# A change to a kernel

A Trainium2 kernel in raw Bass. Each change is traced through the code before it is run; then its result is given, and at the end why.

## The inputs

The reference program's inputs, by name, type and shape:

~~~text
x: float32 [4, 512, 512]
ctx_1024: float32 [4, 512, 256]
L0_attn_w_atten: float32 [1536, 512]
L0_attn_w_proj: float32 [512, 512]
L0_xattn_Wq: float32 [128, 256]
L0_xattn_bq: float32 [128]
L0_xattn_Wk: float32 [128, 256]
L0_xattn_bk: float32 [128]
L0_ffn_W_router: float32 [512, 8]
L0_ffn_We_gate: float32 [8, 512, 352]
L0_ffn_We_up: float32 [8, 512, 352]
L0_ffn_We_down: float32 [8, 352, 512]
L0_ffn_Ws_gate: float32 [512, 704]
L0_ffn_Ws_up: float32 [512, 704]
L0_ffn_Ws_down: float32 [704, 512]
~~~

## The kernel

This version passes the check below. Parts that the changes do not touch are left out, as marked.

~~~python
from contextlib import ExitStack
import numpy as np
import concourse.bass as bass
from concourse import mybir
P = 128
F32 = mybir.dt.float32
F32R = mybir.dt.float32r
I32 = mybir.dt.int32
ALU = mybir.AluOpType
ACT = mybir.ActivationFunctionType
AX_X = mybir.AxisListType.X
BATCHES, TOKENS, DIM = 4, 512, 512
CTX = 256
HEADS, HDIM = 16, 32
EXPERTS, EDIM = 8, 352
# ... lines 16 to 18 left out
TILES = BATCHES * TT
CC = DIM // P
GROUPS = HEADS * HDIM // P
GH = P // HDIM
STEPS = GROUPS * TT
# ... lines 24 to 27 left out
SLOT_COLS = ROUTED_TILES + 2
GU_SIZE, D_SIZE = SLOTS * 2 * DIM * EDIM, SLOTS * EDIM * DIM
EXP_LAG, INVERT_LAG, TURN_LAG, WEIGH_LAG = 1, 2, 3, 4
HCHUNKS = [(f * P, min(P, EDIM - f * P)) for f in range((EDIM + P - 1) // P)]
NF = len(HCHUNKS)
EPS = 1e-5
SCALE = float(HDIM) ** -0.5
MASKED = -1e30
LOWEST = -3e38
PLACES = STEPS * GH
FFN_PLACE = BATCHES * PLACES + 4
QUERIES, KEYS = (-1, -1, 1, 1), (3, 5, 7, 7)
# ... lines 40 to 46 stand in the diff
SAME_VALUE_COPIES = (13, 16, 24, 26)
# ... lines 48 to 61 stand in the diff
    energy=(12, 13, 15, 16), energy_max=(12, 13, 15, 16), energy_exp=(14, 15, 16, 21), energy_divide=(15, 18, 21, 25),
    attention_turn=(32, 34, 34, 35), attention_copy=(33, 34, 35, 35),
    second_stats=(23, 31, 31, 32), second_variance=(33,), second_scale=(36, 37, 40, 41), second_turn=(40, 41, 42, 43),
# ... lines 65 to 71 stand in the diff
    project=((16, 16, 17, 17), (18, 18, 19, 19), (20, 20, 21, 21), (22, 22, 23, 23)), add_projected=(18, 20, 22, 24),
    second_stats=(19, 21, 23, 25), second_variance=(26,), attention_turn=(25, 26, 27, 27), attention_copy=(25, 26, 27, 28),
# ... lines 74 to 80 stand in the diff
            return stack.enter_context(nc.sbuf_tensor(name, shape, dt))
        def sem(name):
            return stack.enter_context(nc.semaphore(name))
        def under(name, shape, dt=F32):
            with ExitStack() as at:
                return at.enter_context(nc.sbuf_tensor(name, shape, dt))
        with ExitStack() as low:
            xnT_low = low.enter_context(nc.sbuf_tensor("xnT_low", [P, CC, TOKENS], F32R))
            wqk_high = [low.enter_context(nc.sbuf_tensor(f"wqk_high{g}", [P, CC, 2 * P], F32R)) for g in range(GROUPS)]
        acc = sb("acc", [P, TILES, DIM])
        ident = sb("ident", [P, P])
# ... lines 92 to 100 left out
        def sb(name, shape, dt=F32):
            return attention.enter_context(nc.sbuf_tensor(name, shape, dt))
# ... lines 103 to 108 left out
        assert (2 + CC + 4) * TOKENS >= 2 * CC * EDIM + NF * DIM
# ... lines 110 to 140 left out
        bias_sb = sb("bias_sb", [P, 2])
        iota8 = sb("iota8", [P, TT, EXPERTS])
        power = sb("power", [P, TT])
        class Norm:
            def __init__(self, name):
                self.stats = sb(name + "_stats", [P, TT, 6])
# ... lines 147 to 160 left out
        silu_unused = sb("silu_unused", [P, 1])
# ... lines 162 to 171 left out
        RES = (BATCHES - 1) * TT
        def weight_pieces():
            values = [tuple(w[:, c:c + 2, :] for w in (wv_sb, wv_high, wv_low)) for c in (0, 2)]
# ... lines 175 to 187 left out
        def sb(name, shape, dt=F32):
            return stack.enter_context(nc.sbuf_tensor(name, shape, dt))
        gu_raw = sb("gu_raw", [P, 2 * CC, EDIM])
        d_raw = sb("d_raw", [P, NF, DIM])
        gu_hi, d_hi, gu_lo, d_lo = [], [], [], []
        def weight_slot(k):
            gu_hi.append(sb(f"gu_hi{k}", [P, 2 * CC, EDIM], F32R))
            d_hi.append(sb(f"d_hi{k}", [P, NF, DIM], F32R))
            gu_lo.append(sb(f"gu_lo{k}", [P, 2 * CC, EDIM], F32R))
            d_lo.append(sb(f"d_lo{k}", [P, NF, DIM], F32R))
        weight_slot(0)
        class Path:
            def __init__(self, name, xT_bank, buffers):
# ... lines 201 to 211 left out
                self.h_done = sem(name + "_h_done")
                self.hT_mm = sem(name + "_hT_mm")
# ... lines 214 to 216 left out
                self.y_out = sem(name + "_y_out")
        G_BANK, U_BANK, HT_BANK, Y_BANK, COUNT_BANK = 0, 1, 5, 3, 7
        shared = Path("shared", None, 2)
        sg = sb("sg", [P, EDIM])
        hidden = sb("hidden", [P, NF * P])
        h_hi = sb("h_hi", [P, NF, P], F32R)
        h_lo = sb("h_lo", [P, NF, P], F32R)
# ... lines 224 to 236 left out
        both = sb("both", [P, TILES, EXPERTS])
        tots = sb("tots", [P, TILES, EXPERTS])
        before = sb("before", [P, TILES + 1, EXPERTS])
# ... lines 240 to 252 left out
        ps = stack.enter_context(nc.psum_tensor("ps", [P, 8, 512], F32))
        S_BANK, T_BANK, O_BANK, QK_BANK, X_BANK = 0, 2, 4, 5, 6
        HALVES = (slice(0, TOKENS // 2), slice(TOKENS // 2, TOKENS))
# ... lines 256 to 265 left out
        def unit(G, i, half=0):
# ... lines 267 to 272 left out
        def first_bank(b, t):
            if b == 0:
                return X_BANK + t % 2
            return X_BANK if t % 2 == (b == 1) else QK_BANK
        def first_norm_places(b):
# ... lines 278 to 288 stand in the diff
        TABLE_PLACES = (36, 36, 37, 37, 38, 38, 39, 39)
        LAG, STORE_LAG = 2, 5
        def shared_step(place):
            return divmod(place - 1, 3)
        INVERSE_COLS = [slice(TOKENS - P, TOKENS)] * (TT - 1) + [slice(TOKENS - 2 * P, TOKENS - P)]
# ... lines 294 to 300 left out
        def group_start(G):
            b, g = divmod(G, GROUPS)
            return b * PLACES + (g - 1) * STEPS if g else (b - 1) * PLACES
        def units_at(place, early_at, first_at, at):
            return [(G, i) for G in range(1, ALL_GROUPS)
                    for i, when in enumerate(early_at[G] if G in early_at else at if G % GROUPS else first_at)
                    if group_start(G) + when == place]
        def chunks_at(place, start, at):
            return [c for c in range(CC) if max(0, start + at[c]) == place]
        def tiles_at(place, start, at):
            return [t for t, when in enumerate(at) if start + when == place]
        def cross_at(place):
            for p in range(BATCHES):
                since = place - (p + 1) * PLACES
# ... lines 315 to 392 left out
        cur_copied = sem("cur_copied")
        x_arrived = sem("x_arrived")
        y_stored = sem("y_stored")
        y_all = sem("y_all")
        y_cleared = sem("y_cleared")
# ... lines 398 to 403 stand in the diff
        W_LOADS = 5
        STACK = 2 * 3 * 16
        ROUTER_LINKS = 20
        def weight_chunks(gu, d):
            return ([gu[:, i:i + 2, :] for i in range(0, 2 * CC, 2)] +
                    [d[:, 0:NF - 1, :], d[0:HCHUNKS[-1][1], NF - 1, :]])
# ... lines 410 to 416 left out
        out_v = out.rearrange("(t p) d -> p t d", p=P)
# ... lines 418 to 424 left out
        def _(sp):
            def stack_high(G, i, half=0, cols=slice(0, TOKENS), done=stacked):
                sp.wait_ge(rope_high, unit(G, i, half) + 1)
                for j in ((0, 1), (0, 2))[i]:
                    sp.dma_start(stacks[G % 2][i][j * HDIM:(j + 1) * HDIM, :, cols].bitcast(F32),
                                 rope_b[i][:, cols]).then_inc(done, 16)
            def stack_low(G, i, half=0, cols=slice(0, TOKENS), done=stacked):
                j = (2, 1)[i]
                sp.wait_ge(rope_done, unit(G, i, half) + 1)
                sp.dma_start(stacks[G % 2][i][j * HDIM:(j + 1) * HDIM, :, cols].bitcast(F32),
                             rope_a[i][:, cols]).then_inc(done, 16)
# ... lines 436 to 444 left out
            def load_residual(p):
# ... lines 446 to 448 left out
                sp.dma_start(acc[:, RES:RES + TT, :], x_v[p]).then_inc(residual_loaded, 16)
# ... lines 450 to 453 left out
            def store_mixed(p):
                sp.wait_ge(xm_added, p * TT + TT)
                sp.dma_start(mixed_v[:, p * TT:(p + 1) * TT, :], acc[:, RES:RES + TT, :]).then_inc(mixed_stored, 16)
# ... lines 457 to 465 left out
            def load_weights(s):
                if not isinstance(s, int) or s:
                    sp.wait_ge(lo_made, s * WC)
                f0, fn = HCHUNKS[-1]
                sp.dma_start(gu_raw[:], gu_v[:, bass.ds(s * (2 * CC), 2 * CC), :]).then_inc(raw_loaded, 16)
                sp.dma_start(d_raw[:, 0:NF - 1, :], d_v[bass.ds(s * EDIM, (NF - 1) * P), :]
                             .rearrange("(f p) n -> p f n", p=P)).then_inc(raw_loaded, 16)
                sp.dma_start(d_raw[0:fn, NF - 1, :], d_v[bass.ds(s * EDIM + f0, fn), :]).then_inc(raw_loaded, 16)
# ... lines 474 to 489 left out
            for half, done in enumerate((stacked_first, stacked)):
                stack_high(0, 0, half, HALVES[half], done)
                stack_low(0, 0, half, HALVES[half], done)
# ... lines 493 to 499 left out
            RAW_X, RESIDUAL, LOAD_ACC = 8, 3, (BATCHES - 1) * PLACES + 48
            LAST_PROJECTION = (BATCHES - 1) * PLACES + 62
            FIRST_TOKENS = (BATCHES - 1) * PLACES + 56
            WEIGHTS_PLACE = group_start(ALL_GROUPS - 1) + ROPE_SUM[1]
            for place in range(FFN_PLACE):
                for G, i in units_at(place, OWN_SUM, FIRST_ROPE_SUM, ROPE_SUM):
                    stack_high(G, i)
                    stack_low(G, i)
                if place == group_start(1) + OWN_SUM[1][1]:
                    load_x(1)
                if place == group_start(2) + OWN_SUM[2][1]:
                    for dst, src in ((wq_sb[:], wqT.rearrange("(c p) n -> p c n", p=P)),
                                     (wk_sb[:], wkT.rearrange("(c p) n -> p c n", p=P)),
                                     (wr_sb[:], wr.rearrange("(c p) n -> p c n", p=P)),
                                     (bias_sb[:, 0:1], bq), (bias_sb[:, 1:2], bk)):
                        sp.dma_start(dst, src).then_inc(w_loaded, 16)
                    load_context(0)
                b, at = divmod(place, PLACES)
                if at == CROSS["energy"][-1] + 1 and 0 < b < BATCHES:
                    load_context(b)
                if at == RAW_X and 0 < b < BATCHES - 1:
                    load_x(b + 1)
                if at == RESIDUAL and 0 < b < BATCHES:
# ... lines 523 to 526 left out
                if place == LOAD_ACC:
# ... lines 528 to 530 left out
                    sp.dma_start(acc[:, 0:2 * TT, :], mixed_v[:, 0:2 * TT, :]).then_inc(acc_loaded, 16)
# ... lines 532 to 538 left out
                for p, since, when in cross_at(place):
                    if since in when["store_mixed"]:
                        store_mixed(p)
                    if since in when["store"]:
                        store_xn3(p)
                    if since in when["store_turned"]:
# ... lines 545 to 547 left out
            sp.dma_start(acc[:, 2 * TT:RES, :], mixed_v[:, 2 * TT:RES, :]).then_inc(acc_loaded, 16)
# ... lines 549 to 560 left out
            def store_tiles(e):
                lo, hi = block_range(sp, e)
                with sp.Fori(lo, hi) as j:
                    sp.wait_ge(routed.y_out, j + 2)
# ... lines 565 to 577 left out
            sp.wait_ge(y_stored, total * 16 + 16)
            sp.nop().then_inc(y_all, 1)
            for j in range(TILES + 3, 2 * TILES + STORE_LAG):
                if j < 2 * TILES:
                    load_tokens(j)
# ... lines 583 to 592 stand in the diff
            nc.gpsimd.memset(ident[:], 0.0).then_inc(zeroed, 1)
            nc.gpsimd.memset(power[:], -0.5).then_inc(zeroed, 1)
            pool.wait_ge(zeroed, 3)
            nc.gpsimd.affine_select(out=ident[:], in_=ident[:], compare_op=ALU.not_equal, fill=1.0, base=0,
                                    pattern=[[-1, P]], channel_multiplier=1).then_inc(consts, 1)
# ... lines 598 to 610 left out
            def times_sine(G, i, half=0, cols=slice(0, TOKENS)):
                low = rope_a[i][:, cols]
                pool.wait_ge(rope_raw, 2 * unit(G, i, half) + 1)
                nc.gpsimd.tensor_tensor(low, low, sin_sb[:, cols], ALU.mult).then_inc(rope_sine, 1)
            def low_of_sum(G, i, half=0, cols=slice(0, TOKENS)):
                low, high = rope_a[i][:, cols], rope_b[i][:, cols]
                pool.wait_ge(rope_high, unit(G, i, half) + 1)
                nc.gpsimd.tensor_tensor(low.bitcast(F32R), low, high, ALU.subtract).then_inc(rope_done, 1)
# ... lines 619 to 627 left out
            for half in range(2):
                times_sine(0, 0, half, HALVES[half])
                times_sine(0, 1, half, HALVES[half])
                low_of_sum(0, 0, half, HALVES[half])
                low_of_sum(0, 1, half, HALVES[half])
            for place in range(FFN_PLACE):
                for G, i in units_at(place, OWN_RAW, FIRST_ROPE_RAW, ROPE_RAW):
                    times_sine(G, i)
                for G, i in units_at(place, OWN_SUM, FIRST_ROPE_SUM, ROPE_SUM):
                    low_of_sum(G, i)
                if place // PLACES < BATCHES - 1 and place % PLACES in (LN1 if place // PLACES else FIRST_LN1)["variance"]:
                    root(norm1, place // PLACES + 1)
# ... lines 640 to 696 left out
        def _(act):
            def copy_turned(norm, k, t, dst, bank):
                act.wait_ge(norm.turned, k * TT + t + 1)
                nc.scalar.copy(dst, ps[:, bank, :].rearrange("p (c n) -> p c n", c=CC)).then_inc(norm.copied, 1)
# ... lines 701 to 704 left out
            def weight_high(k):
                raw, high, low = pieces[k]
                nc.scalar.copy(high, raw).then_inc(w_high, 1)
            def exponentials(n, h):
# ... lines 709 to 712 left out
                nc.scalar.activation(pr, pr, ACT.Exp, bias=nb[:, n % 2, h:h + 1], scale=SCALE,
                                     accum_out=sums[:, n % 2, h:h + 1]).then_inc(exp_done, 1)
            def copy_probsT(n, h):
# ... lines 716 to 719 left out
                nc.scalar.copy(probsT[n % 2][:, h, 0:w], ps[:, T_BANK + h % 2, 0:w]).then_inc(pT_done, 1)
            def copy_inverse(n):
# ... lines 722 to 725 left out
                nc.scalar.copy(inverseT[:, G % 2, i * P:(i + 1) * P], ps[:, T_BANK, INVERSE_COLS[i]])\
                    .then_inc(inverse_done, 1)
            def copy_values(b, t, bank):
# ... lines 729 to 731 left out
                nc.scalar.copy(value_tile(b, t), ps[:, bank, :].rearrange("p (g n) -> p g n", g=GROUPS)).then_inc(v_done, 1)
            def cross(place):
                for p, since, when in cross_at(place):
                    for i in tiles_at(since, 0, when["context_copy"]):
                        act.wait_ge(qk2_mm, 2 * p + 2)
                        nc.scalar.activation(ctx_sb[:, i, :], ps[:, X_BANK + 1 - i, :], ACT.Identity,
                                             bias=bias_sb[:, i:i + 1], scale=1.0).then_inc(qk2_done, 1)
                    for t in tiles_at(since, 0, when["energy_exp"]):
# ... lines 740 to 745 left out
                        nc.scalar.activation(xn[:, t, :], ps[:, X_BANK + t % 2, :], ACT.Exp, bias=a_nb[:, t:t + 1],
                                             scale=1.0, accum_out=a_sums[:, t:t + 1]).then_inc(e_exp, 1)
                    for t in tiles_at(since, 0, when["attention_copy"]):
                        act.wait_ge(aT_mm, p * TT + t + 1)
                        act.wait_ge(proj_mm, p * TT + TT)
                        nc.scalar.copy(attT[:, :, t * P:(t + 1) * P],
# ... lines 752 to 757 left out
                        copy_turned(norm2, p, t, xn_xT[:, t, :, :], second_bank(p, t))
                    for t in tiles_at(since, 0, when["third_copy"]):
                        copy_turned(norm3, p, t, xn_xT[:, t, :, :], X_BANK + t % 2)
                    if since in when["router_copy"]:
                        act.wait_ge(r_mm, p + 1)
# ... lines 763 to 769 stand in the diff
                src, dst = weight_chunks(gu_raw, d_raw)[i], weight_chunks(gu_hi[buf], d_hi[buf])[i]
                nc.scalar.copy(dst, src).then_inc(hi_made, 1)
            def attend(place):
                h = place % GH
                n = step_at(place, EXP_LAG)
                if n is not None:
# ... lines 776 to 784 left out
                for b in range(BATCHES):
                    for t in tiles_at(place, b * PLACES, value_places(b)[1]):
                        copy_values(b, t, QK_BANK if b else FIRST_VALUE_BANKS[t])
                for b in range(1, BATCHES):
                    for t in tiles_at(place, (b - 1) * PLACES, first_norm_places(b)["copy"]):
                        copy_first_turned(b, t)
                for k, at in enumerate(SPLIT_WEIGHTS):
                    if place == at:
                        weight_high(k)
                cross(place)
                if place in SPLIT_PLACES:
                    if place == SPLIT_PLACES[0]:
                        act.wait_ge(raw_loaded, RAW)
                        act.wait_ge(s_mm, (ALL_STEPS - TT) * GH)
                    high_part(0, 0, SPLIT_PLACES.index(place))
            def split(n, buf, parts):
                for i in parts:
                    high_part(n, buf, i)
            def turn(path, j):
# ... lines 804 to 810 left out
                nc.scalar.copy(path.xT_hi[buf][:], source.rearrange("p (c n) -> p c n", c=CC)).then_inc(path.xT_hi_done, 1)
            def silu(path, j):
                act.wait_ge(path.gu_mm, j + 1)
                nc.scalar.activation(sg[:], ps[:, G_BANK, 0:EDIM], ACT.Silu).then_inc(path.sg_done, 1)
            def hidden_high(path, j):
                act.wait_ge(path.hT_mm, j + 1)
                nc.scalar.copy(h_hi[:], ps[:, HT_BANK, 0:NF * P].rearrange("p (f n) -> p f n", f=NF))\
                    .then_inc(path.h_hi_done, 1)
            def put_routed(j):
                act.wait_ge(routed.y_mm, j + 1)
                act.wait_ge(y_stored, j * 16 + 16)
                nc.scalar.copy(y_sb[:], ps[:, Y_BANK, :]).then_inc(routed.y_out, 1)
            def stack_first_keys(half, done):
                cols = HALVES[half]
                act.wait_ge(rope_high, unit(0, 1, half) + 1)
                for j in (0, 2):
                    act.dma_start(stacks[0][1][j * HDIM:(j + 1) * HDIM, :, cols].bitcast(F32), rope_b[1][:, cols])\
                        .then_inc(done, 16)
                act.wait_ge(rope_done, unit(0, 1, half) + 1)
                act.dma_start(stacks[0][1][HDIM:2 * HDIM, :, cols].bitcast(F32), rope_a[1][:, cols]).then_inc(done, 16)
            for t in range(TT):
                copy_first_turned(0, t)
            for half, done in enumerate((stacked_first, stacked)):
                stack_first_keys(half, done)
            for place in range(FFN_PLACE):
                attend(place)
            turn(shared, 0)
            for place in range(SHARED_PLACES):
                for half in range(2):
                    attend(FFN_PLACE + 2 * place + half)
# ... lines 841 to 854 stand in the diff
                    high_part(1, 1, place - NEXT_SPLIT)
            hidden_high(shared, TILES - 1)
            act.wait_ge(slots_ready, 2)
            for e in range(EXPERTS):
                lo, hi = block_range(act, e)
# ... lines 860 to 868 stand in the diff
                if e == 0:
                    act.wait_ge(shared.y_mm, TILES)
                split(e + 2, e % 2, range(CC, WC))
                with act.Fori(lo + 1, hi) as j:
                    silu(routed, j)
                    turn(routed, j + 1)
                    put_routed(j - 1)
                    hidden_high(routed, j)
            for j in range(TILES, 2 * TILES):
                if j + 1 < 2 * TILES:
                    turn(shared, j + 1)
                silu(shared, j)
# ... lines 881 to 887 stand in the diff
            for _ in range(WARM):
                nc.tensor.matmul(ps[:, S_BANK, 0:P], mask[:, 0:P], mask[:, 0:P], start=True, stop=True)
            pe.wait_ge(consts, 3)
            def turn_tile(norm, k, t, bank):
                pe.wait_ge(norm.scaled, k * TT + t + 1)
                for c in range(CC):
                    part = xn_xT[:, t, c, :] if norm is norm1 else xn[:, t, c * P:(c + 1) * P]
                    last = nc.tensor.transpose(ps[:, bank, c * P:(c + 1) * P], part, ident[:])
                last.then_inc(norm.turned, 1)
# ... lines 897 to 922 left out
            def project_qk(G, i, chunks, bank, cols=slice(0, TOKENS)):
# ... lines 924 to 940 left out
                at = slice(i * P, (i + 1) * P)
                high, low = wqk_high[g], wqk_low[g]
                products = ((high, xnT_high), (high, xnT_low), (low, xnT_high)) if b else ((wqk[g], xnT),)
                for c in chunks:
                    for k, (w, xT) in enumerate(products):
                        last = nc.tensor.matmul(ps[:, bank, cols], w[:, c, at], xT[:, c, cols],
                                                start=(c == 0 and k == 0), stop=(c == CC - 1 and k == len(products) - 1))
                if CC - 1 in chunks:
                    last.then_inc(qk_mm, 1)
            def values(b, t, chunks, bank=QK_BANK):
# ... lines 951 to 966 left out
                for c in chunks:
                    for k, (xT, w) in enumerate(products):
# ... lines 969 to 984 left out
            def turn_probs(n, h):
# ... lines 986 to 992 left out
                for j in range(n % TT + 1):
                    last = nc.tensor.transpose(ps[:, T_BANK + h % 2, j * P:(j + 1) * P],
                                               probs[n % TT][:, h, j * P:(j + 1) * P], ident[:])
                last.then_inc(pT_mm, 1)
            def turn_inverse(n, turned):
# ... lines 998 to 1000 left out
                nc.tensor.transpose(ps[:, T_BANK, INVERSE_COLS[n % TT]], inverse[:, n % 2, :], ident[:])\
                    .then_inc(inverse_mm, 1)
            def weigh(n):
# ... lines 1004 to 1010 left out
                for j in range(i + 1):
                    v = value_tile(b, j)
                    for h in range(GH):
                        last = nc.tensor.matmul(ps[h * HDIM:(h + 1) * HDIM, O_BANK, i * P:(i + 1) * P],
# ... lines 1015 to 1017 left out
                last.then_inc(pv_mm, 1)
# ... lines 1019 to 1033 left out
            def project_context(p, i):
# ... lines 1035 to 1044 left out
                for c in range(NCTX):
                    last = nc.tensor.matmul(ps[:, X_BANK + 1 - i, :], w[:, c, :], ctx_sb[:, c, :],
                                            start=(c == 0), stop=(c == NCTX - 1))
                last.then_inc(qk2_mm, 1)
# ... lines 1049 to 1055 left out
            def turn_attention(p, t):
# ... lines 1057 to 1061 left out
                for c in range(TT):
                    last = nc.tensor.transpose(ps[:, X_BANK + t % 2, c * P:(c + 1) * P],
                                               xn[:, t, c * P:(c + 1) * P], ident[:])
                last.then_inc(aT_mm, 1)
            def mix(p, t, chunks):
# ... lines 1067 to 1076 left out
                for c in chunks:
                    last = nc.tensor.matmul(ps[:, X_BANK + t % 2, :], xn_xT[:, t, c, :], attT[:, c, :],
                                            start=(c == 0), stop=(c == TT - 1))
                if TT - 1 in chunks:
                    last.then_inc(xm_mm, 1)
            def router(p):
                pe.wait_ge(norm3.copied, p * TT + TT)
                for c in range(CC):
                    last = nc.tensor.matmul(ps[c * HDIM:(c + 1) * HDIM, X_BANK, :], wr_sb[:, c, :], xn_xT[:, :, c, :],
                                            start=True, stop=True, skip_group_check=True)
                last.then_inc(r_mm, 1)
            def turn_router(p):
                pe.wait_ge(r_copied, p + 1)
                for t in range(TT):
                    last = nc.tensor.transpose(ps[:, X_BANK, t * P:(t + 1) * P], logits_sb(p)[:, t * P:(t + 1) * P], ident[:])
                last.then_inc(r_turned, 1)
# ... lines 1093 to 1115 left out
            def attend(place):
# ... lines 1117 to 1139 left out
                for b in range(1, BATCHES):
                    for t in tiles_at(place, (b - 1) * PLACES, first_norm_places(b)["turn"]):
                        turn_first(b, t)
                cross(place)
            def turn(path, j):
                pe.wait_ge(path.x_loaded, j + 1)
                for c in range(CC):
                    last = nc.tensor.transpose(ps[:, path.xT_bank, c * P:(c + 1) * P], path.x[:, c * P:(c + 1) * P], ident[:])
                last.then_inc(path.x_turned, 1)
            def gate_up(path, j, buf, chunks=range(CC)):
# ... lines 1150 to 1152 left out
                high, low = path.xT_hi[k], path.xT_lo[k]
                for c in chunks:
                    for i, (xT, w) in enumerate(((high, gu_hi[buf]), (high, gu_lo[buf]), (low, gu_hi[buf]))):
                        for m, bank in enumerate((G_BANK, U_BANK)):
                            last = nc.tensor.matmul(ps[:, bank, 0:EDIM], xT[:, c, :], w[:, m * CC + c, :],
                                                    start=(c == 0 and i == 0), stop=(c == CC - 1 and i == 2))
                if chunks[-1] == CC - 1:
                    last.then_inc(path.gu_mm, 1)
            def down(path, j, buf):
                pe.wait_ge(path.hT_done, j + 1)
                for f, (f0, fn) in enumerate(HCHUNKS):
                    for i, (h, w) in enumerate(((h_hi, d_hi[buf]), (h_hi, d_lo[buf]), (h_lo, d_hi[buf]))):
                        last = nc.tensor.matmul(ps[:, Y_BANK, :], h[0:fn, f, :], w[0:fn, f, :],
                                                start=(f == 0 and i == 0), stop=(f == NF - 1 and i == 2))
                last.then_inc(path.y_mm, 1)
            def turn_hidden(path, j):
                pe.wait_ge(path.h_done, j + 1)
                for f in range(NF):
                    last = nc.tensor.transpose(ps[:, HT_BANK, f * P:(f + 1) * P], hidden[:, f * P:(f + 1) * P], ident[:])
                last.then_inc(path.hT_mm, 1)
            for half in range(2):
# ... lines 1174 to 1178 left out
                for i in range(2):
                    pe.wait_ge(wqk_loaded[i], 16)
                    project_qk(0, i, range(CC), FIRST_QK_BANKS[half][i], HALVES[half])
# ... lines 1182 to 1186 left out
            for place in range(SHARED_PLACES):
# ... lines 1188 to 1196 left out
                for part in tiles_at(place, 0, TABLE_PLACES):
                    pe.wait_ge(columns_made, 1 + part * LANE_PART // TILES)
                    pe.wait_ge(lanes_made, part + 1)
                    for i in range(part * LANE_PART, (part + 1) * LANE_PART):
                        last = nc.tensor.matmul(ps[:, COUNT_BANK, 2 * P:2 * P + SLOT_COLS], in_lane[:, i, :],
                                                in_column[:, i, :], start=(i == 0), stop=(i == 2 * TILES - 1))
                    if part == len(TABLE_PLACES) - 1:
                        last.then_inc(table_mm, 1)
# ... lines 1205 to 1210 left out
                if j >= 0 and step == 1:
                    gate_up(shared, j, 0, range(CC // 2, CC))
                    if j == TILES - 1:
                        turn(routed, 0)
                if j >= 0 and step == 2:
                    if j:
                        pe.wait_ge(shared.y_out, j)
                        down(shared, j - 1, 0)
                    turn_hidden(shared, j)
            pe.wait_ge(slots_ready, 2)
            for e in range(EXPERTS):
# ... lines 1222 to 1226 left out
                turn(routed, lo + 1)
                if e == 0:
                    pe.wait_ge(shared.y_out, TILES)
                    down(shared, TILES - 1, 0)
                else:
                    pe.wait_ge(routed.y_out, lo)
                    down(routed, lo - 1, e % 2)
                turn_hidden(routed, lo)
                if e == 0:
                    pe.wait_ge(shared.y_out, TILES + 1)
                with pe.Fori(lo + 1, hi) as j:
                    gate_up(routed, j, (e + 1) % 2)
                    turn(routed, j + 1)
                    pe.wait_ge(routed.y_out, j)
                    down(routed, j - 1, (e + 1) % 2)
                    turn_hidden(routed, j)
            pe.wait_ge(lo_made, SLOTS * WC)
            for j in range(TILES, 2 * TILES):
                gate_up(shared, j, 1)
                if j == TILES:
                    total = pe.value_load(first_i[0:1, EXPERTS:EXPERTS + 1], min_val=EXPERTS * LEAST, max_val=ROUTED_TILES)
                    pe.wait_ge(routed.y_out, total)
                    down(routed, total - 1, 0)
                else:
                    if j == TILES + 1:
# ... lines 1252 to 1260 stand in the diff
            def tile_stats(norm, b, t):
                source = raw_x(t) if norm is norm1 else acc[:, RES + t, :]
                nc.vector.bn_stats(norm.stats[:, t, :], source).then_inc(norm.stats_made, 1)
            def variances(norm, k):
                per = 2 * TT
                dve.wait_ge(norm.stats_made, k * per + TT)
                pass_wait(dve)
                for t in range(TT):
                    nc.vector.bn_aggr(norm.mv[:, t, :], norm.stats[:, t, :]).then_inc(norm.stats_made, 1)
                dve.wait_ge(norm.stats_made, k * per + per)
                nc.vector.tensor_scalar(norm.veps[:], norm.mv[:, :, 1], EPS, None, ALU.add).then_inc(norm.var_made, 1)
            def scale(norm, k, b, t):
                if t == 0:
                    dve.wait_ge(norm.root_made, k + 1 + (norm is norm1 and k > 0))
                source, dst = (raw_x(t), raw_x(t)) if norm is norm1 else (acc[:, RES + t, :], xn[:, t, :])
                nc.vector.tensor_scalar(dst, source, norm.mv[:, t, 0:1], norm.rstd[:, t:t + 1],
                                        ALU.subtract, ALU.mult).then_inc(norm.scaled, 1)
            pieces = weight_pieces()
            def weight_low(k):
                raw, high, low = pieces[k]
# ... lines 1281 to 1285 left out
                nc.vector.tensor_tensor(low, raw, high.bitcast(F32), ALU.subtract).then_inc(w_split, 1)
            swap = [i ^ GH for i in range(32)]
            def rope_products(G, i, bank, half=0, cols=slice(0, TOKENS)):
                raw, low, high = ps[:, bank, cols], rope_a[i][:, cols], rope_b[i][:, cols]
# ... lines 1290 to 1294 left out
                nc.vector.stream_shuffle(low, raw, swap).then_inc(rope_raw, 1)
                nc.vector.tensor_tensor(high, raw, cos_sb[:, cols], ALU.mult).then_inc(rope_raw, 1)
            def rope_add(G, i, half=0, cols=slice(0, TOKENS)):
                low, high = rope_a[i][:, cols], rope_b[i][:, cols]
                dve.wait_ge(rope_sine, unit(G, i, half) + 1)
                dve.wait_ge(rope_raw, 2 * unit(G, i, half) + 2)
                nc.vector.tensor_tensor(low, low, high, ALU.add).then_inc(rope_sum, 1)
                dve.wait_ge(rope_sum, unit(G, i, half) + 1)
                nc.vector.tensor_copy(high.bitcast(F32R), low).then_inc(rope_high, 1)
            def mask_and_max(n, h):
# ... lines 1305 to 1309 left out
                nc.vector.tensor_tensor_reduce(probs[n % TT][:, h, 0:w], ps[:, S_BANK + h % 2, 0:w],
                                               mask[:, TOKENS - w:], 1.0, LOWEST, ALU.add, ALU.max,
# ... lines 1312 to 1335 left out
            def add_to_residual(p, t, ready, added):
# ... lines 1337 to 1339 left out
                at = acc[:, RES + t, :]
                nc.vector.tensor_tensor(at, at, ps[:, X_BANK + t % 2, :], ALU.add)\
                    .then_inc(added, 1)
            def first_norm(place):
                b = place // PLACES + 1
                if b < BATCHES:
                    start = (b - 1) * PLACES
                    for t in tiles_at(place, start, first_norm_places(b)["stats"]):
# ... lines 1348 to 1351 left out
                    if place - start in first_norm_places(b)["variance"]:
                        variances(norm1, b)
                    for t in tiles_at(place, start, first_norm_places(b)["scale"]):
                        scale(norm1, b, b, t)
                    for t in tiles_at(place, start, first_norm_places(b)["low"]):
                        dve.wait_ge(norm1.copied, b * TT + t + 1)
                        cols = slice(t * P, (t + 1) * P)
                        nc.vector.tensor_tensor(xnT_low[:, :, cols], ps[:, first_bank(b, t), :].rearrange("p (c n) -> p c n", c=CC),
                                                xnT_high[:, :, cols].bitcast(F32), ALU.subtract).then_inc(xnT_low_done, 1)
# ... lines 1361 to 1370 left out
            def route(b, part):
# ... lines 1372 to 1379 left out
                if part == 0:
# ... lines 1381 to 1383 left out
                    nc.vector.tensor_tensor(r_t[:], r_lg[:], wide(r_m[:]), ALU.subtract).then_inc(r_shift, 1)
# ... lines 1385 to 1437 left out
            def low_part(n, buf, i):
                dve.wait_ge(hi_made, n * WC + (i + 1))
                src, high, dst = (weight_chunks(gu, d)[i] for gu, d in
                                  ((gu_raw, d_raw), (gu_hi[buf], d_hi[buf]), (gu_lo[buf], d_lo[buf])))
                nc.vector.tensor_tensor(dst, src, high.bitcast(F32), ALU.subtract).then_inc(lo_made, 1)
            def first_stats(half):
# ... lines 1444 to 1450 left out
                for t in tiles:
                    nc.vector.bn_aggr(norm1.mv[:, t, :], norm1.stats[:, t, :]).then_inc(norm1.stats_made, 1)
                dve.wait_ge(norm1.stats_made, 4 * half + 4)
                at = slice(2 * half, 2 * half + 2)
                nc.vector.tensor_scalar(norm1.veps[:, at], norm1.mv[:, at, 1], EPS, None, ALU.add).then_inc(norm1.var_made, 1)
# ... lines 1456 to 1475 left out
            for path in (shared, routed):
                dve.nop().then_inc(path.y_out, 1)
# ... lines 1478 to 1484 left out
            def add_choices():
                dve.wait_ge(xn3_stored, 16 * BATCHES)
                nc.vector.tensor_tensor(both[:], onehot[:, 0], onehot[:, 1], ALU.add).then_inc(both_done, 1)
# ... lines 1488 to 1531 left out
            def mark_lanes(part):
                at = slice(part * LANE_PART, (part + 1) * LANE_PART)
                nc.vector.tensor_tensor(in_lane[:, at, :], lane_f[:, at].unsqueeze(2).to_broadcast([P, LANE_PART, P]),
                                        lanes[:].unsqueeze(1).to_broadcast([P, LANE_PART, P]),
                                        ALU.is_equal).then_inc(lanes_made, 1)
            def turn(path, j):
# ... lines 1538 to 1540 left out
                nc.vector.tensor_tensor(path.xT_lo[buf][:], source.rearrange("p (c n) -> p c n", c=CC),
                                        path.xT_hi[buf][:].bitcast(F32), ALU.subtract).then_inc(path.xT_done, 1)
            def gate_by_up(path, j):
                dve.wait_ge(path.sg_done, j + 1)
                nc.vector.tensor_tensor(hidden[:, 0:EDIM], sg[:], ps[:, U_BANK, 0:EDIM], ALU.mult).then_inc(path.h_done, 1)
            def hidden_low(path, j):
                dve.wait_ge(path.h_hi_done, j + 1)
                nc.vector.tensor_tensor(h_lo[:], ps[:, HT_BANK, 0:NF * P].rearrange("p (f n) -> p f n", f=NF),
                                        h_hi[:].bitcast(F32), ALU.subtract).then_inc(path.hT_done, 1)
            def add_shared(j):
                dve.wait_ge(shared.y_mm, j + 1)
                if j == 0:
                    dve.wait_ge(acc_loaded, 32)
                if j >= TILES:
                    dve.wait_ge(shared.y_out, j - TILES + 2)
                nc.vector.tensor_tensor(acc[:, j % TILES, :], acc[:, j % TILES, :], ps[:, Y_BANK, :], ALU.add)\
                    .then_inc(shared.y_out, 1)
            def add_picked(t):
                dve.wait_ge(pick_loaded[t % 2], (t // 2) * 32 + 32)
                if t < TILES - 1:
                    dve.wait_ge(shared.y_out, TILES + t + 2)
                else:
                    dve.wait_ge(shared.y_out, t + 2)
                for k in range(2):
                    nc.vector.scalar_tensor_tensor(
                        out=acc[:, t, :], in0=picked[:, t % 2, k, :], scalar=weight[:, k, t:t + 1], in1=acc[:, t, :],
                        op0=ALU.mult, op1=ALU.add).then_inc(acc_link, 1)
# ... lines 1568 to 1570 left out
            for t in range(2):
                scale(norm1, 0, 0, t)
            first_stats(1)
            dve.wait_ge(tables_loaded, 32)
            rope_products(0, 0, FIRST_QK_BANKS[0][0], 0, HALVES[0])
            dve.wait_ge(norm1.root_made, 2)
            for t in range(2, TT):
                scale(norm1, 0, 0, t)
            rope_products(0, 1, FIRST_QK_BANKS[0][1], 0, HALVES[0])
            for i in range(2):
                rope_add(0, i, 0, HALVES[0])
            for i in range(2):
                rope_products(0, i, FIRST_QK_BANKS[1][i], 1, HALVES[1])
            for i in range(2):
                rope_add(0, i, 1, HALVES[1])
# ... lines 1586 to 1588 left out
            nc.vector.memset(hidden[:, EDIM:NF * P], 0.0).then_inc(padded, 1)
            dve.wait_ge(padded, 1)
            turn(shared, 0)
            for place in range(SHARED_PLACES):
# ... lines 1593 to 1595 left out
                if j >= 0 and step == 1:
                    turn(shared, j + 1)
                if j >= 0 and step == 2:
                    gate_by_up(shared, j)
                    if j == TILES - 1:
                        turn(routed, 0)
                if j >= 1 and step == 0:
                    if j >= 2:
                        add_shared(j - 2)
                    hidden_low(shared, j - 1)
# ... lines 1606 to 1619 left out
                for part, at in enumerate(LANE_PLACES):
                    if place == at:
# ... lines 1622 to 1624 left out
                    nc.vector.tensor_copy(table[:], ps[:, COUNT_BANK, 2 * P:2 * P + SLOT_COLS]).then_inc(table_made, 1)
                if place - NEXT_SPLIT in range(WC):
                    low_part(1, 1, place - NEXT_SPLIT)
            add_shared(TILES - 2)
            hidden_low(shared, TILES - 1)
            for e in range(EXPERTS):
# ... lines 1631 to 1640 stand in the diff
                for i in range(CC, WC):
                    low_part(e + 2, e % 2, i)
                with dve.Fori(lo + 1, hi) as j:
                    gate_by_up(routed, j)
                    turn(routed, j + 1)
                    hidden_low(routed, j)
            for j in range(TILES, 2 * TILES):
                if j + 1 < 2 * TILES:
                    turn(shared, j + 1)
# ... lines 1650 to 1656 stand in the diff
                        add_picked(t - LAG)
                    elif t == TILES // 2:
                        add_picked(t - LAG)
                        add_picked(t - 1)
# ... lines 1661 to 1667 stand in the diff
    by_feature = np.repeat(np.arange(HDIM // 2), 2)
    sign = np.tile(np.array([-1.0, 1.0], np.float32), HDIM // 2)
    cos = np.cos(angle)[:, by_feature].T
    sin = (np.sin(angle)[:, by_feature] * sign).T
    return (np.ascontiguousarray(np.repeat(cos, GH, axis=0), np.float32),
# ... lines 1673 to 1676 left out
def kernel(**inputs):
# ... lines 1678 to 1682 left out
    gate, up = (np.split(i[n], SHARED, axis=1) for n in ("L0_ffn_Ws_gate", "L0_ffn_Ws_up"))
    first_gu, second_gu = (np.stack([g, u])[None] for g, u in zip(gate, up))
    first_d, second_d = (d[None] for d in np.split(i["L0_ffn_Ws_down"], SHARED, axis=0))
# ... lines 1686 to 1703 left out
~~~

## The check

Each version is built for the chip and then run in the instruction-level simulator with its race detector on. The run must end, and the outputs must be finite and agree with the reference within bounds. A version can fail by a data race, a semaphore race, a deadlock, NaN or inf, wrong values, a read of memory that it has not written, or a refusal by the build. The simulator fills memory that was never written with NaN and refuses most reads of bytes that still belong to an earlier tile.

## Change 1, to the kernel above

~~~diff
--- before.py
+++ after.py
@@ -40,7 +40,7 @@
 ROPE_RAW, ROPE_SUM = (1, 7), (4, 9)
 FIRST_QUERIES, FIRST_KEYS = (45, 45, 46, 47), (50, 51, 51, 52)
 FIRST_ROPE_RAW, FIRST_ROPE_SUM = (47, 53), (49, 55)
-SPLIT_WEIGHTS = (28, 46, 52, 57, 70, 78)
+SPLIT_WEIGHTS = (18, 46, 52, 57, 70, 78)
 VALUES = ((-5, -5, -3, -3), (9, 9, 10, 10), (11, 12, 12, 14), (24, 24, 25, 26))
 VALUE_COPIES = (-3, 10, 14, 26)
 SAME_VALUES = ((9, 9, 10, 11), (14, 15, 15, 16), (24, 24, 24, 24), (25, 25, 26, 26))
@@ -48,14 +48,14 @@
 OWN_QUERIES = {1: (1, 1, 1, 4), 2: (-2, -2, -1, 0), 3: (-11, -9, -6, -2), 4: (46, 47, 47, 48),
                10: (1, 1, 2, 2), 15: (-1, -1, 1, 1)}
 OWN_KEYS = {1: (3, 7, 7, 7), 2: (0, 2, 3, 3), 3: (-1, 1, 3, 3), 4: (48, 49, 51, 51), 10: (4, 5, 7, 7), 15: (3, 3, 4, 5)}
-OWN_RAW = {1: (5, 8), 2: (0, 5), 3: (0, 7), 4: (49, 55), 10: (2, 7), 15: (1, 5)}
-OWN_SUM = {1: (7, 10), 2: (3, 8), 3: (3, 9), 4: (51, 57), 10: (5, 9), 15: (3, 7)}
+OWN_RAW = {1: (5, 8), 2: (0, 5), 3: (0, 7), 4: (49, 55), 10: (2, 7), 15: (1, 6)}
+OWN_SUM = {1: (7, 10), 2: (3, 8), 3: (3, 9), 4: (51, 57), 10: (5, 9), 15: (3, 8)}
 FIRST_VALUES = ((-1, -1, -1, -1), (5, 7, 7, 9), (9, 10, 10, 10), (10, 10, 12, 13))
 FIRST_VALUE_COPIES = (-1, 10, 11, 14)
-LN1 = dict(stats=(13, 15, 17, 19), variance=(22,), scale=(25, 27, 28, 29), turn=(39, 40, 41, 42), copy=(39, 40, 41, 42),
-           low=(40, 41, 42, 43))
-FIRST_LN1 = dict(LN1, stats=(22, 25, 27, 29), variance=(31,), scale=(33, 34, 35, 36), turn=(40, 41, 42, 43), copy=(40, 41, 42, 43),
-                 low=(41, 42, 43, 44))
+LN1 = dict(stats=(13, 15, 17, 19), variance=(22,), scale=(25, 27, 28, 29), turn=(39, 40, 42, 43), copy=(39, 40, 42, 43),
+           low=(40, 41, 43, 44))
+FIRST_LN1 = dict(LN1, stats=(22, 25, 27, 29), variance=(31,), scale=(34, 36, 37, 38), turn=(40, 41, 43, 44), copy=(40, 41, 43, 44),
+                 low=(41, 42, 44, 45))
 CROSS = dict(
     project=((17, 18, 19, 19), (23, 24, 25, 26), (22, 23, 25, 30), (30, 31, 31, 32)), add_projected=(20, 26, 31, 32),
     context=(2, 8), context_copy=(7, 9),
@@ -65,7 +65,7 @@
     second_copy=(40, 41, 42, 43),
     mix=((44, 44, 45, 45), (46, 46, 49, 49), (47, 47, 53, 55), (55, 55, 57, 57)), add_mixed=(46, 49, 55, 57),
     third_stats=(47, 51, 55, 58), third_variance=(59,), third_scale=(60, 60, 60, 63), third_turn=(61, 61, 62, 65),
-    third_copy=(61, 62, 63, 64), store_mixed=(59,), store=(63,), store_turned=(67,), router=(67,), router_copy=(68,), router_turn=(69,), route=(70, 72, 87))
+    third_copy=(61, 62, 63, 64), store_mixed=(59,), store=(63,), store_turned=(67,), router=(67,), router_copy=(68,), router_turn=(69,), route=(70, 72, 87), route_exp=(70,))
 LAST_CROSS = dict(
     CROSS, context=(2, 7), context_copy=(7, 9), energy=(10, 11, 14, 15), energy_max=(10, 11, 14, 15),
     energy_exp=(12, 14, 15, 16), energy_divide=(14, 18, 19, 20),
@@ -74,7 +74,7 @@
     second_scale=(28, 28, 29, 29), second_turn=(30, 30, 31, 31), second_copy=(30, 31, 31, 32),
     mix=((33, 33, 34, 34), (35, 35, 36, 36), (37, 37, 38, 38), (39, 39, 40, 40)), add_mixed=(35, 37, 39, 41),
     third_stats=(36, 38, 40, 42), third_variance=(43,), third_scale=(45, 45, 46, 46), third_turn=(47, 47, 48, 48),
-    third_copy=(47, 48, 48, 49), store_mixed=(), router=(50,), router_copy=(50,), router_turn=(52,), route=(52, 53, 54))
+    third_copy=(47, 48, 48, 49), store_mixed=(), router=(50,), router_copy=(51,), router_turn=(52,), route=(53, 55, 56), route_exp=(54,))
 def build(nc, x, ctxT, waT, wpT, wqT, wkT, bq, bk, wr, we, cosT, sinT, out):
     with ExitStack() as stack:
         def sb(name, shape, dt=F32):
@@ -278,11 +278,14 @@
             return LN1 if b > 1 else FIRST_LN1
         def second_bank(p, t):
             return X_BANK + (t % 2 if p == BATCHES - 1 else 1)
-        SPLIT_PLACES = tuple((BATCHES - 1) * PLACES + at for at in (54, 56, 58, 60, 62, 64))
+        SPLIT_PLACES = tuple((BATCHES - 1) * PLACES + at for at in (51, 52, 53, 55, 65, 67))
         CONSTS, LANE_PART = 7, 4
         WARM = 13
         SHARED_PLACES = 1 + 3 * TILES
         NEXT_SPLIT = 15
+        SILU_PLACES = (1, 25)
+        SOONER = 3
+        LAST_HT_BANKS, LAST_Y_BANKS = (HT_BANK, 4, 6), (Y_BANK, 2)
         BOTH_PLACE, COUNT_PLACE, SUM_PLACE, EXPERT_PLACE, ROW_PLACE, SLOT_PLACE = 27, 28, 29, 30, 31, 32
         COLUMN_PLACES = (33, 34)
         LANE_PLACES = (33, 34, 35, 35, 36, 36, 37, 37)
@@ -398,6 +401,10 @@
         pick_loaded = [sem("pick_loaded0"), sem("pick_loaded1")]
         acc_link = sem("acc_link")
         stored = sem("stored")
+        last_high = sem("last_high")
+        last_low = sem("last_low")
+        last_y = sem("last_y")
+        last_out = sem("last_out")
         waited = sem("waited")
         def pass_wait(eng):
             eng.nop().then_inc(waited, 1)
@@ -583,10 +590,12 @@
                 t = j - TILES - STORE_LAG
                 if t >= 0:
                     sp.wait_ge(acc_link, 2 * (t + 1))
-                    if t == TILES - 1:
-                        sp.wait_ge(shared.y_out, 2 * TILES + 1)
-                    sp.dma_start(out_v[:, t, :], acc[:, t, :]).then_inc(stored, 16)
-            sp.wait_ge(stored, 16 * TILES)
+                    if t < TILES - 1:
+                        sp.dma_start(out_v[:, t, :], acc[:, t, :]).then_inc(stored, 16)
+            for half, cols in enumerate(HALVES):
+                sp.wait_ge(last_out, half + 1)
+                sp.dma_start(out_v[:, TILES - 1, cols], acc[:, TILES - 1, cols]).then_inc(stored, 16)
+            sp.wait_ge(stored, 16 * (TILES + 1))
         @block.gpsimd
         def _(pool):
             nc.gpsimd.memset(mask[:], 0.0).then_inc(zeroed, 1)
@@ -763,7 +772,7 @@
                         if p < BATCHES - 1:
                             act.wait_ge(xn3_stored, 16 * (p + 1))
                         nc.scalar.copy(logits_sb(p), ps[:, X_BANK, :]).then_inc(r_copied, 1)
-                    if since == when["route"][0]:
+                    if since in when["route_exp"]:
                         act.wait_ge(r_shift, p + 1)
                         nc.scalar.activation(r_sc[:], r_t[:], ACT.Exp).then_inc(r_exp, 1)
             def high_part(n, buf, i):
@@ -841,14 +850,14 @@
                 j, step = shared_step(place)
                 if j >= 0 and step == 1:
                     turn(shared, j + 1)
-                    if j == 0:
-                        nc.scalar.activation(silu_unused[:], bias_sb[:, 0:1], ACT.Silu)
                 if j >= 0 and step == 2:
                     silu(shared, j)
                     if j == TILES - 1:
                         turn(routed, 0)
                 if j >= 1 and step == 0:
                     hidden_high(shared, j - 1)
+                if place in SILU_PLACES:
+                    nc.scalar.activation(silu_unused[:], bias_sb[:, 0:1], ACT.Silu)
                 if place - NEXT_SPLIT in range(WC):
                     if place == NEXT_SPLIT:
                         act.wait_ge(raw_loaded, 2 * RAW)
@@ -860,9 +869,10 @@
                 if e == 0:
                     lo = 0
                 act.wait_ge(raw_loaded, (e + 3) * RAW)
-                split(e + 2, e % 2, range(CC))
+                split(e + 2, e % 2, range(SOONER))
                 silu(routed, lo)
                 turn(routed, lo + 1)
+                split(e + 2, e % 2, range(SOONER, CC))
                 if e:
                     put_routed(lo - 1)
                 hidden_high(routed, lo)
@@ -881,7 +891,11 @@
                 if j == TILES:
                     total = act.value_load(first_i[0:1, EXPERTS:EXPERTS + 1], min_val=EXPERTS * LEAST, max_val=ROUTED_TILES)
                     put_routed(total - 1)
-                hidden_high(shared, j)
+                if j < 2 * TILES - 1:
+                    hidden_high(shared, j)
+            act.wait_ge(shared.hT_mm, 2 * TILES)
+            for f in range(NF):
+                nc.scalar.copy(h_hi[:, f, :], ps[:, LAST_HT_BANKS[f], 0:P]).then_inc(last_high, 1)
         @block.tensor
         def _(pe):
             pe.wait_ge(zeroed, 1)
@@ -1252,9 +1266,21 @@
                         pe.wait_ge(routed.y_out, total + 1)
                     pe.wait_ge(shared.y_out, j)
                     down(shared, j - 1, 1)
-                turn_hidden(shared, j)
+                if j < 2 * TILES - 1:
+                    turn_hidden(shared, j)
+            pe.wait_ge(shared.h_done, 2 * TILES)
+            for f in range(NF):
+                last = nc.tensor.transpose(ps[:, LAST_HT_BANKS[f], 0:P], hidden[:, f * P:(f + 1) * P], ident[:])
+            last.then_inc(shared.hT_mm, 1)
             pe.wait_ge(shared.y_out, 2 * TILES)
-            down(shared, 2 * TILES - 1, 1)
+            for half, cols in enumerate(HALVES):
+                for f, (f0, fn) in enumerate(HCHUNKS):
+                    if half == 0:
+                        pe.wait_ge(last_low, f + 1)
+                    for i, (h, w) in enumerate(((h_hi, d_hi[1]), (h_hi, d_lo[1]), (h_lo, d_hi[1]))):
+                        last = nc.tensor.matmul(ps[:, LAST_Y_BANKS[half], cols], h[0:fn, f, :], w[0:fn, f, cols],
+                                                start=(f == 0 and i == 0), stop=(f == NF - 1 and i == 2))
+                last.then_inc(last_y, 1)
         @block.vector
         def _(dve):
             dve.wait_ge(consts, 3)
@@ -1631,10 +1657,12 @@
                 lo, hi = block_range(dve, e)
                 if e == 0:
                     lo = 0
-                for i in range(CC):
+                for i in range(SOONER):
                     low_part(e + 2, e % 2, i)
                 gate_by_up(routed, lo)
                 turn(routed, lo + 1)
+                for i in range(SOONER, CC):
+                    low_part(e + 2, e % 2, i)
                 if e == 0:
                     add_shared(TILES - 1)
                 hidden_low(routed, lo)
@@ -1650,7 +1678,13 @@
                 gate_by_up(shared, j)
                 if j > TILES:
                     add_shared(j - 1)
-                hidden_low(shared, j)
+                if j < 2 * TILES - 1:
+                    hidden_low(shared, j)
+                else:
+                    for f in range(NF):
+                        dve.wait_ge(last_high, f + 1)
+                        nc.vector.tensor_tensor(h_lo[:, f, :], ps[:, LAST_HT_BANKS[f], 0:P], h_hi[:, f, :].bitcast(F32),
+                                                ALU.subtract).then_inc(last_low, 1)
                 t = j - TILES
                 if t >= LAG:
                     if t < TILES // 2:
@@ -1661,7 +1695,10 @@
                     else:
                         add_picked(t - 1)
             add_picked(TILES - 1)
-            add_shared(2 * TILES - 1)
+            for half, cols in enumerate(HALVES):
+                dve.wait_ge(last_y, half + 1)
+                at = acc[:, TILES - 1, cols]
+                nc.vector.tensor_tensor(at, at, ps[:, LAST_Y_BANKS[half], cols], ALU.add).then_inc(last_out, 1)
 def rope_tables():
     theta = (1.0 / np.float32(10000.0) ** (np.arange(0, HDIM, 2, dtype=np.float32) / np.float32(HDIM))).astype(np.float32)
     angle = np.outer(np.arange(TOKENS, dtype=np.float32), theta).astype(np.float32)
~~~

### Trace

1. The diff, in order.
 - `SPLIT_WEIGHTS[0]` 28→18 (`wqk_high[0]`/`wqk_low[0]` pieces).
 - `OWN_RAW[15]`, `OWN_SUM[15]`: key rope one place later (QK bank 5, `rope_a/b`).
 - `LN1`, `FIRST_LN1`: later scale, turn, copy, low (banks 5, 6, 7).
 - `route_exp` added; last `router_copy` 51, `route` (53,55,56).
 - `SPLIT_PLACES` (51,52,53,55,65,67): first weights into `gu_hi[0]`, `d_hi[0]`.
 - New `SILU_PLACES`, `SOONER`, `LAST_HT_BANKS` (5,4,6), `LAST_Y_BANKS` (3,2); four semaphores.
 - SP: the last token tile is stored in halves.
 - ACT: dummy Silu at places 1 and 25; chunk 3 split after `turn`; last hidden tile copied per chunk.
 - PE: last transposes into three banks, last down product in two halves.
 - DVE: matching low parts and half adds.

2. Constants: PLACES = 64, FFN_PLACE = 260, TILES = 16, WC = 6, NF = 3, chunks 128, 128, 96.

3. Group 15 starts at 3*64+2*16 = 224. Its last key chunk is at 229, the key rope now at 230, the sum at 232. The stack DMAs issue at place 232 and `WEIGHTS_PLACE` is 224+9 = 233, still after them. Scores of group 15 start at 240. No order flips.

4. Does the later LN1 miss the first queries? For b=1 the lows end at 45 and `OWN_QUERIES[4]` starts at 46. For b=2 and 3 the lows end at 44 and `FIRST_QUERIES` starts at 45. Banks for b=1: t=2 takes QK at 43 and its low is at 44, before the projection at 46. For b=2, t=2 takes bank 6 at 42 with its low at 43, and mix of tile 0 takes bank 6 at 44. The waits of `mix` and `turn_first` are left out; they name counts, and the order of uses is kept in the printed places. `second_bank` is 7 for p<3, so it does not meet bank 6.

5. `weight_high(0)` at place 18 has no wait of its own. Is `wqk[0]` loaded for ACT? ACT waits for the first key rope through `rope_high` in `stack_first_keys`, ahead of place 0, so a product that multiplies by it was already awaited. `acc` is laid over `wqk_high[0]`; the waits before its loads are in left-out lines.

6. The first split is now at 192+51 = 243. `act.wait_ge(s_mm, (ALL_STEPS - TT) * GH)` asks for 240 increments, which PE reaches near place 239, and raw weights were queued at 233. No cycle is visible. The last two parts are at 257 and 259, below 260, so the loop reaches both. The overlay of slot 0 on attention buffers is left out; the explicit guard stands ahead of the first write, and the d parts are moved later.

7. Last route: since = 4+2*place+half. PE router at 50, ACT copy at 51, PE turn at 52, DVE part 0 at 53, ACT Exp at 54 (place 25), DVE parts at 55 and 56 (place 26). `BOTH_PLACE` is 27, so `onehot` is written first. Other batches keep Exp at 70, equal to `route[0]`. The producer precedes the consumer everywhere.

8. Dummy Silu at place 25: it comes after `attend` issued the Exp, so it preloads the table. It reads `bias_sb` and writes `silu_unused`, both of attention scope. Could slot 1, split at places 15 to 20, lie over them? The neighbouring `power`, `iota8` and Norm buffers are live until since 43 to 56, which overlaps those splits, so a slot over that cluster would already break them. The addresses themselves are not printed; risk remains. Between the two writes to `silu_unused` ACT waits in `silu` on `gu_mm`, which follows ACT's own later `turn`, so they are ordered, and nothing reads it.

9. Expert loop, e=0: ACT makes highs 0,1,2, silu(0), turn(1), high 3; DVE makes lows 0,1,2, gate_by_up(0), turn(1), low 3. `hi_made` thresholds remain n*6+i+1 in the same order. Could ACT's `turn` need low 3 of set e+2? PE works with set e+1 in buffer (e+1)%2, complete from the previous round. For e=7 the same holds, and shared tiles wait on `lo_made` SLOTS*WC. Chunk 3 of buffer e%2 is overwritten later than before, so its old readers are still past. Closed.

10. Tail, hidden tile 31. PE at j=31 runs down(30), then waits `h_done` 32, given by `gate_by_up(31)`. Transposes go to banks 5, 4, 6, and `hT_mm` reaches 32. ACT waits 32 and copies f=0,1,2, `last_high` 1..3; DVE waits f+1 and writes `h_lo`, `last_low` 1..3. While DVE reads bank 5, ACT reads bank 4, so no collision. Overwriting `h_hi` and `h_lo` is safe: down(30) precedes the transposes on PE, whose matmuls complete in program order.

11. Are banks 4, 6 and 2 free? The Path banks for x are left out. Any shared x tile is read by ACT and DVE before gate_by_up(31) in their FIFO order; routed turns are earlier still. So `h_done` 32 covers these readers, attention included.

12. `shared.y_out`: one nop plus adds 0..30 gives 32, matching `pe.wait_ge(shared.y_out, 2 * TILES)`; bank 3 is free. DVE performs add 30 before waiting on `last_high`, so no deadlock. Half 0 writes bank 3 cols 0:256, half 1 bank 2 cols 256:512; DVE reads bank 3 while PE writes bank 2. Each half starts with `start` true and ends with one `last_y`. Weights of buffer 1 are complete.

13. Final add: `at` halves of `acc[:, 15]` follow `add_picked(15)`, which for this tile waits `acc_link` 32 after its last add. Is that a same-engine hazard? The old `add_shared(31)` stood behind the same wait; the vector page warns of stale tails where there is none. Here both halves come after that wait. The two adds inside `add_picked` are chained by an `acc_link` wait too.

14. SP: for t=15 it waits `acc_link` 32, then `last_out` 1 and 2, storing disjoint halves; `stored` ends at 15+2 = 17 DMAs = 16*17, equal to the wait. The dropped `y_out` 33 wait has no remaining printed user.

15. Nothing printed fails. The riskiest new access is the pair of writes to banks 4, 6 and 2 at the tail, closed by `pe.wait_ge(shared.h_done, 2 * TILES)`; the unprinted overlays for the earlier splits and the dummy Silu keep some doubt. The forecast is a pass, with a data race next.

Verdict before the run: it passes the check (chance of passing: 76 in 100).

### Result

The version passed the check. It also gave the right result on a Trainium2 chip.

## Why change 1 passed

A near version failed with a data race:

~~~text
PsumBankConflict: PSUM bank conflict (core 0): DVE READ(ps) and the earlier Activation READ(ps) both use PSUM bank 5, partitions 0-31, and nothing orders them: the earlier instruction is Activation instruction #1009 and engine DVE is only synchronized with Activation instructions through #1007.
Prior Instruction I-3048 : ACT TensorCopy out=[dt.float32r@h_hi_set+256:[[384, 128], [1, 128]]] in=[dt.float32@ps_set+2816:[[4096, 128], [1, 128]]]  update:S[last_high]++1
[cut]
~~~

From that version to this one (the hunks that bear on the fault; 2 others are left out):

~~~diff
--- before.py
+++ after.py
@@ -286,4 +286,5 @@
         SILU_PLACES = (1, 25)
         SOONER = 3
+        LAST_HT_BANKS, LAST_Y_BANKS = (HT_BANK, 4, 6), (Y_BANK, 2)
         BOTH_PLACE, COUNT_PLACE, SUM_PLACE, EXPERT_PLACE, ROW_PLACE, SLOT_PLACE = 27, 28, 29, 30, 31, 32
         COLUMN_PLACES = (33, 34)
@@ -895,5 +896,5 @@
             act.wait_ge(shared.hT_mm, 2 * TILES)
             for f in range(NF):
-                nc.scalar.copy(h_hi[:, f, :], ps[:, HT_BANK, f * P:(f + 1) * P]).then_inc(last_high, 1)
+                nc.scalar.copy(h_hi[:, f, :], ps[:, LAST_HT_BANKS[f], 0:P]).then_inc(last_high, 1)
         @block.tensor
         def _(pe):
@@ -1266,5 +1267,10 @@
                     pe.wait_ge(shared.y_out, j)
                     down(shared, j - 1, 1)
-                turn_hidden(shared, j)
+                if j < 2 * TILES - 1:
+                    turn_hidden(shared, j)
+            pe.wait_ge(shared.h_done, 2 * TILES)
+            for f in range(NF):
+                last = nc.tensor.transpose(ps[:, LAST_HT_BANKS[f], 0:P], hidden[:, f * P:(f + 1) * P], ident[:])
+            last.then_inc(shared.hT_mm, 1)
             pe.wait_ge(shared.y_out, 2 * TILES)
             for half, cols in enumerate(HALVES):
@@ -1678,5 +1684,5 @@
                     for f in range(NF):
                         dve.wait_ge(last_high, f + 1)
-                        nc.vector.tensor_tensor(h_lo[:, f, :], ps[:, HT_BANK, f * P:(f + 1) * P], h_hi[:, f, :].bitcast(F32),
+                        nc.vector.tensor_tensor(h_lo[:, f, :], ps[:, LAST_HT_BANKS[f], 0:P], h_hi[:, f, :].bitcast(F32),
                                                 ALU.subtract).then_inc(last_low, 1)
                 t = j - TILES
~~~

The easiest place to break was the last hidden tile. ACT now signals `last_high` after each chunk, so DVE starts on chunk 0 while ACT is still copying later chunks.

In the near version all three chunks lay in `HT_BANK`, bank 5. DVE waited for `last_high` 1, which orders it only behind ACT's first copy. The message names that gap: the earlier read is Activation #1009, and DVE is synchronized only through #1007. I-3048 writes `h_hi_set+256` and reads `ps_set+2816`, which is 5*512+256, so it is chunk 2 in bank 5. The DVE read is likely chunk 0, behind #1007.

The rule comes from the message and from the Trainium skill's PSUM page: two engines must not be in one bank and quadrant unordered, two reads and disjoint columns included.

Here `LAST_HT_BANKS` puts the chunks in banks 5, 4 and 6. Each DVE read still waits `dve.wait_ge(last_high, f + 1)`, which covers the only ACT copy from its bank. Ordinary tiles keep all chunks in bank 5 and are protected by one copy with one increment, awaited in `hidden_low`.

PE reaches the new banks only after `pe.wait_ge(shared.h_done, 2 * TILES)`, which follows DVE's and ACT's earlier queue work.

The trace in hindsight. The forecast was right. Step 10 decided it: separate banks for ACT and DVE, with a `last_high` wait for each chunk. Step 12 did the same for the output halves in banks 3 and 2.

Step 7 is false in one place: "DVE parts at 55 and 56 (place 26)". With since = 4+2*place+half, 55 is place 25, half 1; only 56 is place 26. `BOTH_PLACE` 27 still comes later.

Step 1 is loose in its line on `LN1` and `FIRST_LN1`: only `FIRST_LN1` gets a later scale, and `first_bank` gives these batches bank 5 or 6, never 7. Step 4 uses the right banks.

Steps 4, 5, 6, 8 and 11 rested partly on left-out waits, overlays or the Path banks. The simulator's pass settles that no race was found there. Step 13's adds are ordered by the `acc_link` wait in `add_picked`; the chip run gave the right result.

To carry over. When one PSUM copy is split into chunks with a semaphore count each, so that a second engine can follow chunk by chunk, check that the chunks lie in different banks, because disjoint columns of one bank still conflict, even for two reads.
